# A change to a kernel

A Trainium2 kernel in raw Bass. Each change is traced through the code before it is run; then its result is given, and at the end why.

## The inputs

From the reference program:

~~~python
kernel_name = 'mk_seq_postln_d1_jaxref_r8_1ad984'
_drawn_inputs = setup_inputs
def setup_inputs(seed: int=0):
    np.random.seed(seed)
    _w = jnp.asarray
    def _L0_attn_setup():
        import jax, jax.numpy as jnp
        import numpy as np
        D_MODEL = 256
        N_HEADS = 32
        N_KV_HEADS = 8
        HEAD_DIM = D_MODEL // N_HEADS
        ROPE_BASE = 10000.0
        def _rope_cos_sin(seq_len, dtype):
            inv_freq = 1.0 / ROPE_BASE ** (jnp.arange(0, HEAD_DIM, 2, dtype=jnp.float32) / HEAD_DIM)
            t = jnp.arange(seq_len, dtype=jnp.float32)
            freqs = jnp.einsum('i,j->ij', t, inv_freq)
            emb = jnp.concatenate([freqs, freqs], axis=-1)
            return (jnp.cos(emb).astype(dtype), jnp.sin(emb).astype(dtype))
        def _rotate_half(x):
            x1, x2 = (x[..., :HEAD_DIM // 2], x[..., HEAD_DIM // 2:])
            return jnp.concatenate([-x2, x1], axis=-1)
        key = jax.random.key(seed)
        ks = jax.random.split(key, 5)
        B, S = (1, 256)
        x = jax.random.normal(ks[0], (B, S, D_MODEL), dtype=jnp.float32)
        sc = 1.0 / np.sqrt(D_MODEL)
        Wq = jax.random.normal(ks[1], (D_MODEL, D_MODEL), dtype=jnp.float32) * sc
        Wk = jax.random.normal(ks[2], (N_KV_HEADS * HEAD_DIM, D_MODEL), dtype=jnp.float32) * sc
        Wv = jax.random.normal(ks[3], (N_KV_HEADS * HEAD_DIM, D_MODEL), dtype=jnp.float32) * sc
        Wo = jax.random.normal(ks[4], (D_MODEL, D_MODEL), dtype=jnp.float32) * sc
        return {'x': x, 'Wq': Wq, 'Wk': Wk, 'Wv': Wv, 'Wo': Wo}
    _L0_attn_in = _L0_attn_setup()
    def _L0_ffn_setup():
        import jax, jax.numpy as jnp
        import numpy as np
        def _sparsify_2to4(h):
            B, S, I = h.shape
            g = h.reshape(B, S, I // 4, 4)
            a = jnp.abs(g)
            _, idx = jax.lax.top_k(a, 2)
            pos = jnp.arange(4)
            mask = (pos == idx[..., 0:1]) | (pos == idx[..., 1:2])
            return (g * mask.astype(g.dtype)).reshape(B, S, I)
        key = jax.random.key(seed)
        k1, k2, k3, k4 = jax.random.split(key, 4)
        B, S, H, I = (4, 256, 256, 1024)
        x = jax.random.normal(k1, (B, S, H), dtype=jnp.float32)
        w_gate = jax.random.normal(k2, (H, I), dtype=jnp.float32) / np.sqrt(H)
        w_up = jax.random.normal(k3, (H, I), dtype=jnp.float32) / np.sqrt(H)
        w_down = jax.random.normal(k4, (I, H), dtype=jnp.float32) / np.sqrt(I)
        return {'x': x, 'w_gate': w_gate, 'w_up': w_up, 'w_down': w_down}
    _L0_ffn_in = _L0_ffn_setup()
    _d = {'L0_attn_x': _L0_attn_in['x'], 'L0_attn_Wq': _L0_attn_in['Wq'], 'L0_attn_Wk': _L0_attn_in['Wk'], 'L0_attn_Wv': _L0_attn_in['Wv'], 'L0_attn_Wo': _L0_attn_in['Wo'], 'L0_ffn_w_gate': _L0_ffn_in['w_gate'], 'L0_ffn_w_up': _L0_ffn_in['w_up'], 'L0_ffn_w_down': _L0_ffn_in['w_down']}
    _x0 = _d['L0_attn_x']
    _d['L0_attn_x'] = jax.random.normal(jax.random.fold_in(jax.random.key(seed), 1), (8, 512, 256), dtype=_x0.dtype)
    del _x0
    return _d
def setup_inputs(seed=0):
    import zlib
    import numpy as np
    out = dict(_drawn_inputs(seed))
    spreads = {}
    factors = {}
    for name, (base, spread) in spreads.items():
        noise = np.random.default_rng([zlib.crc32(name.encode()), seed]).standard_normal(out[name].shape)
        drawn = base * np.exp(spread * noise) if base else spread * noise
        out[name] = jnp.asarray(drawn.astype(out[name].dtype))
    for name, factor in factors.items():
        out[name] = (out[name] * factor).astype(out[name].dtype)
    return out
~~~

## The kernel

This version passes the check below. Parts that the changes do not touch are left out, as marked.

~~~python
from contextlib import ExitStack
import numpy as np
import concourse.bass as bass
from concourse import mybir
F32 = mybir.dt.float32
BF16 = mybir.dt.bfloat16
ALU = mybir.AluOpType
ACT = mybir.ActivationFunctionType
AX = mybir.AxisListType
P = 128
B, S, D = 8, 512, 256
H, KV, HD = 32, 8, 8
I = 1024
TT = S // P
KC = D // P
QK = (H + KV) * HD
QKV = QK + KV * HD
GROUPS = H // 4
SLOTS = H
PARTS = 3
AUG = 96
# ... lines 22 to 24 left out
HALF = S // 2
WINDOW = (19, 3)
WO_AT, GU_AT, DN_AT = 0, 5, 17
# ... lines 28 to 37 left out
PT_ORDER = [(0, 0), (1, 0), (2, 0), (0, 2), (1, 2), (2, 2), (0, 1), (1, 1), (2, 1)]
LAG = {"A": 1, "M": 1, "B": 0, "F": -1}
ROPE_CHUNKS = ((0, P), (P, P), (2 * P, 32), (2 * P + 32, 32))
# ... lines 41 to 46 left out
class Batch:
    def __init__(self, first, r=None, stride=2):
        self.first, self.r, self.stride = first, r, stride
    def plus(self, n):
        return Batch(self.first + n, self.r, self.stride)
    @property
    def real(self):
        return self.r is not None or 0 <= self.first < B
    @property
    def parity(self):
        return self.first % 2
    def count(self, per, more):
        v = self.first * per + more
        return max(v, 0) if self.r is None else v + self.r * (self.stride * per)
    @property
    def index(self):
        return self.count(1, 0)
def mb_count(step, name):
    n = 0
    for stage in "AMBF":
        per = sum(1 for _, _, s in MB_USES if s == stage)
        b = step.plus(LAG[stage])
        n = n + (b.count(per, 0) if step.r is not None else per * min(max(b.first, 0), B))
    here = 0
    for _, use, stage in MB_USES:
        if step.plus(LAG[stage]).real:
            here += 1
        if use == name:
            return n + here
    raise KeyError(name)
class Unit:
    def __init__(self, batch, half):
        self.batch, self.half = batch, half
    @property
    def real(self):
        return self.batch.real
    def count(self, per, more):
        return self.batch.count(2 * per, per * self.half + more)
def units(step, slot):
    last, this = step.plus(-1), step
    for unit, at in ((Unit(last, 0), slot + SLOTS - WINDOW[0]), (Unit(last, 1), slot - WINDOW[1]),
# ... lines 88 to 95 stand in the diff
    return v if unit.batch.r is not None else min(max(v, 1), 20 * B)
def ma_free(unit, name):
    v = ma_count(unit, name) - 2
    return v if unit.batch.r is not None else max(v, 0)
def steps(eng):
# ... lines 101 to 107 left out
def layer_kernel(nc, x, xT, wqkv, wo, wg, wu, wd, ident, cos, sin, out):
    nc.disable_value_cache = True
    with ExitStack() as ctx:
        def sb(name, shape, dt=F32):
            return ctx.enter_context(nc.sbuf_tensor(name, shape, dt))
        def ps(name, shape, dt=F32):
            return ctx.enter_context(nc.psum_tensor(name, shape, dt))
        def sem(name):
            return ctx.enter_context(nc.semaphore(name))
        wqkv_sb = sb("wqkv_sb", [P, KC, QKV])
# ... lines 118 to 120 left out
        wd_sb = sb("wd_sb", [P, 8, D])
        id_f = sb("id_f", [P, P])
        id_b = sb("id_b", [P, P], BF16)
        cos_sb = sb("cos_sb", [P, TT, HD])
        sin_sb = sb("sin_sb", [P, TT, HD])
        half_neg = sb("half_neg", [P, 2])
# ... lines 127 to 133 stand in the diff
        k_stack = [sb(f"k_stack{n}", [P, KV, S], BF16) for n in range(2)]
        v_aug = [sb(f"v_aug{n}", [P, TT, KV, 32]) for n in range(2)]
        row_max = sb("row_max", [P, 2, 2, H // 2])
        max_rest = sb("max_rest", [P, 2, H // 2])
        neg_part = sb("neg_part", [P, 2, PARTS, H // 2], BF16)
        neg_T = sb("neg_T", [PARTS * H // 2, 2, HALF], BF16)
# ... lines 140 to 143 left out
        feat_T = sb("feat_T", [P, KC, HALF])
# ... lines 145 to 149 left out
        gate = sb("gate", [P, 2, 256])
        hid = sb("hid", [P, 8, HALF])
        mag = sb("mag", [P, 4, 256])
        beats = sb("beats", [P, 6, 256], BF16)
        wins = sb("wins", [P, 4, 256], BF16)
        ps_m = ps("ps_m", [P, 2, 512])
        ps_s = ps("ps_s", [P, 2, 512])
        ps_o = ps("ps_o", [P, 512])
# ... lines 158 to 174 stand in the diff
        aug_in = [sem("aug_in0"), sem("aug_in1")]
        st_ready = sem("st_ready")
        exp_done = sem("exp_done")
        pv_done = sem("pv_done")
        oT_copied = sem("oT_copied")
        recip_made = sem("recip_made")
        summed = [sem("summed1"), sem("summed2")]
        stat_made = [sem("stat_made1"), sem("stat_made2")]
        var_made = [sem("var_made1"), sem("var_made2")]
        rstd_made = [sem("rstd_made1"), sem("rstd_made2")]
        ln_done = [sem("ln_done1"), sem("ln_done2")]
        tanh_done = sem("tanh_done")
        gate_made = sem("gate_made")
        mag_made = sem("mag_made")
        compared = sem("compared")
        wins_made = sem("wins_made")
        sparse_made = sem("sparse_made")
        rot_step = sem("rot_step")
        neg_step = sem("neg_step")
        wins_step = sem("wins_step")
        v_zeroed = sem("v_zeroed")
# ... lines 196 to 201 stand in the diff
            sp.dma_start(xT_sb[:], xT[0]).then_inc(xT_in, 16)
            for dst, src in ((id_f, ident), (cos_sb, cos), (sin_sb, sin)):
# ... lines 204 to 220 stand in the diff
                if store:
                    sp.wait_ge(ln_done[1], unit.count(2, 2))
                    sp.dma_start(dram, xr[:, sl, :]).then_inc(out_done, 16)
                else:
                    sp.wait_ge(out_done, unit.count(16, -16))
                    sp.dma_start(xr[:, sl, :], dram).then_inc(x_in, 16)
            def move_maxima(step, b, q):
                sp.wait_ge(mb_read, mb_count(step, f"mt{q}"))
                hf, hh = q // 2, q % 2
                sp.dma_start(q_stack[b.parity][AUG:AUG + 3, 16 * hh:16 * hh + 16, HALF * hf:HALF * hf + HALF],
                             neg_T[:, q % 2, :]).then_inc(aug_in[q % 2], 16)
            for step in steps(sp):
                bA, bM, bB, bF = (step.plus(LAG[s]) for s in "AMBF")
                if bF.real:
                    move_x(Unit(bF, 1), False)
                if bA.plus(1).real:
                    sp.wait_ge(mb_filled, mb_count(step, "qkv3"))
                    sp.dma_start(xT_sb[:], xT[bA.plus(1).index]).then_inc(xT_in, 16)
                if bB.real:
# ... lines 240 to 258 stand in the diff
                    move_x(Unit(bF, 1), True)
                if bM.real:
                    move_maxima(step, bM, 0)
            sp.wait_ge(out_done, 32 * B)
        @block.tensor
        def _(pe):
            pe.wait_ge(early_in, 16 * 4)
# ... lines 266 to 274 stand in the diff
            def key_scores(step, slot, i):
                b = step.plus(LAG["B"])
                g, pair, kt, hf = key_tile(slot, i)
                n = 4 * slot + i
                head = 4 * g + 2 * pair
# ... lines 280 to 287 stand in the diff
                if quad == 0:
                    pe.wait_ge(v_built, b.count(1, 1))
                if quad % 4 == 0:
                    pe.wait_ge(oT_copied, b.count(8, quad // 4))
                pe.wait_ge(exp_done, b.count(128, 4 * quad + 4))
                for i in range(4):
                    g, pair, kt, hf = key_tile(quad, i)
                    mm = nc.tensor.matmul(ps_o[32 * i:32 * i + 32, :], v_aug[b.parity][:, kt, g, :],
# ... lines 296 to 302 stand in the diff
                    for t in range(2):
                        for h in range(2):
                            mm = nc.tensor.transpose(mb[:, (2 * t + h) * P:(2 * t + h + 1) * P],
                                                     oT_sb[:, (2 * h + t) * P:(2 * h + t + 1) * P], id_f[:])
                elif name.startswith("oT"):
                    half = int(name[2:])
                    pe.wait_ge(mb_read, mb_count(step, "ott7" if half else "ott3"))
                    for kc in range(KC):
                        for t in range(2):
                            mm = nc.tensor.transpose(mb[:, (2 * kc + t) * P:(2 * kc + t + 1) * P],
                                                     o_sb[:, t, kc * P:(kc + 1) * P], id_f[:])
                elif name.startswith("xT"):
                    half = int(name[2:])
                    pe.wait_ge(ln_done[0], Unit(b, half).count(2, 2))
                    for kc in range(KC):
                        for t in range(2):
                            mm = nc.tensor.transpose(mb[:, (2 * kc + t) * P:(2 * kc + t + 1) * P],
                                                     xr[:, 2 * half + t, kc * P:(kc + 1) * P], id_f[:])
                elif name.startswith("qkv"):
# ... lines 322 to 333 stand in the diff
                        for tt in range(TT):
                            mm = nc.tensor.transpose(mb_b[0:w, k * S + tt * P:k * S + (tt + 1) * P],
                                                     part[:, i, tt, c * P:c * P + w], id_b[:])
                else:
                    q = int(name[2:])
                    pe.wait_ge(neg_made, b.count(4, q + 1))
                    pe.sem_inc(passed, 1)
                    for qt in range(2):
                        mm = nc.tensor.transpose(mb_b[0:PARTS * H // 2, qt * P:(qt + 1) * P],
                                                 neg_part[:, qt, :, :].rearrange("p a h -> p (a h)"), id_b[:])
                mm.then_inc(mb_filled, 1)
            def project(step, unit, i):
                t, kc = i // 2, i % 2
                if i == 0:
# ... lines 348 to 354 stand in the diff
            def gate_up(step, unit, f, i):
                kc = i % 2
                if i == 0:
# ... lines 358 to 364 stand in the diff
                    mm.then_inc(ma_filled, 1)
            def down(unit, k):
# ... lines 367 to 374 stand in the diff
            for step in steps(pe):
                bM, bB = step.plus(LAG["M"]), step.plus(LAG["B"])
                for slot in range(SLOTS):
                    for i in range(4):
                        if bB.real:
# ... lines 380 to 395 left out
                    if bB.real and slot >= 1:
                        values(step, slot - 1)
                if bB.real:
                    values(step, SLOTS - 1)
# ... lines 400 to 407 stand in the diff
                if i == 0:
                    act.wait_ge(pv_done, b.count(32, slot - 1))
                act.wait_ge(st_ready, b.count(128, n + 1))
                nc.scalar.activation(prob[:, n % 8, :], ps_s[:, n % 2, :], ACT.Exp, scale=SCALE).then_inc(exp_done, 1)
            def output_copy(b, g, last_use):
                act.wait_ge(pv_done, b.count(32, 4 * g + 4))
                if last_use is not None:
                    act.wait_ge(mb_filled, last_use)
                nc.scalar.copy(oT_sb[:], ps_o[:]).then_inc(oT_copied, 1)
            def side(step, slot, i):
                for at, name, stage in MB_USES:
                    b = step.plus(LAG[stage])
                    if at != (slot, i) or not b.real or name.startswith("ott"):
                        continue
                    act.wait_ge(mb_filled, mb_count(step, name))
                    if name.startswith("qkv"):
                        tt = int(name[3:])
# ... lines 425 to 437 stand in the diff
                            cp = nc.scalar.copy(part_T[0:w, 2 * u:2 * u + len(chunks), :],
                                                mb_b[0:w, 0:len(chunks) * S].rearrange("p (k t) -> p k t", t=S))
                            cp.then_inc(mb_read, 1)
                        else:
                            nc.scalar.copy(part_T[0:P, 2 * u, :], mb_b[0:P, 0:S])
                            nc.scalar.copy(part_T[0:KV * HD, 2 * u + 1, :], mb_b[0:KV * HD, S:2 * S]).then_inc(mb_read, 1)
                    elif name.startswith("mt"):
# ... lines 445 to 447 left out
                        nc.scalar.copy(neg_T[:, q % 2, :], mb_b[0:n, 0:HALF]).then_inc(mb_read, 1)
                    else:
                        unit = Unit(b, int(name[2:]))
                        if name.startswith("xT"):
                            act.wait_ge(ma_filled, ma_count(unit, "wo"))
                        else:
                            act.wait_ge(ma_filled, ma_count(unit, "gu0") - 3 if unit.batch.r is not None else
                                        max(ma_count(unit, "gu0") - 3, 0))
                        nc.scalar.copy(feat_T[:].rearrange("p k t -> p (k t)"), mb[:, :]).then_inc(mb_read, 1)
            for step in steps(act):
                bB, bF = step.plus(LAG["B"]), step.plus(LAG["F"])
                for slot in range(SLOTS):
                    if slot == 1 and bF.real:
                        output_copy(bF, 7, mb_count(step.plus(-1), "ott6"))
                    if slot % 4 == 1 and slot >= 5 and bB.real:
                        g = slot // 4 - 1
                        prev = f"ott{g - 1}" if g else "ott7"
                        output_copy(bB, g, mb_count(step, prev) if g or bF.real else None)
                    for i in range(4):
                        if bB.real:
                            exps(step, slot, i)
                        for unit, at in units(step, slot):
# ... lines 470 to 476 stand in the diff
                                act.wait_ge(ma_read, ma_count(unit, f"gu{4 * t + 3}"))
# ... lines 478 to 491 stand in the diff
                head, qt = max_tile(n)
                q = n // 32
                if n % 32 == 0:
                    dve.wait_ge(neg_made, b.count(4, q - 1))
# ... lines 496 to 498 left out
            def normalise_group(step, b, name):
                g = int(name[3:])
                dve.wait_ge(mb_filled, mb_count(step, name))
                t = mb[:, :].rearrange("p (t i c) -> p t i c", t=2, i=8)
                nc.vector.reciprocal(recip[:], t[:, :, :, HD]).then_inc(recip_made, 1)
                dve.wait_ge(recip_made, b.count(8, g + 1))
                o = o_sb[:, :, 64 * (g % 4):64 * (g % 4) + 64].rearrange("p t (i d) -> p t i d", i=8)
                nc.vector.tensor_tensor(o, t[:, :, :, 0:HD], recip[:].unsqueeze(3).broadcast_to([P, 2, 8, HD]),
                                        ALU.mult).then_inc(mb_read, 1)
            def residual(unit, norm, name):
# ... lines 509 to 515 stand in the diff
                    nc.vector.bn_stats(stats[:, first + k, :], xr[:, first + k, :]).then_inc(summed[norm], 1)
                    dve.wait_ge(summed[norm], unit.count(2, k + 1))
                    dve.sem_inc(passed, 1)
                    nc.vector.bn_aggr(mv[:, first + k, :], stats[:, first + k, :]).then_inc(stat_made[norm], 1)
            def normalise(unit, norm):
                dve.wait_ge(rstd_made[norm], unit.count(1, 1))
                for tt in (2 * unit.half, 2 * unit.half + 1):
                    nc.vector.tensor_scalar(xr[:, tt, :], xr[:, tt, :], mv[:, tt, 0:1], rstd[:, tt:tt + 1],
# ... lines 524 to 530 stand in the diff
                nc.vector.scalar_tensor_tensor(out=hid[:, f, :], in0=g, scalar=0.5, in1=ma[:, bank, HALF:2 * HALF],
                                               op0=ALU.mult, op1=ALU.mult).then_inc(ma_read, 1)
            def compare(unit, t):
                dve.wait_ge(mag_made, unit.count(2, t + 1))
                dve.wait_ge(wins_made, unit.count(2, t))
# ... lines 536 to 539 left out
            def sparsify(unit, t):
                dve.wait_ge(wins_made, unit.count(2, t + 1))
                for j, (op, bound) in enumerate(((ALU.is_ge, 2.0), (ALU.is_ge, 1.0), (ALU.is_ge, 0.0), (ALU.is_le, 1.0))):
                    h = hid[:, 4 * t + j, :]
                    last = nc.vector.scalar_tensor_tensor(out=h, in0=wins[:, j, :], scalar=bound, in1=h,
                                                          op0=op, op1=ALU.mult)
# ... lines 546 to 551 stand in the diff
                            row_maximum(bB, 4 * (slot + LEAD) + i)
                        if slot >= H - LEAD and bM.real:
                            row_maximum(bM, 4 * (slot + LEAD - H) + i)
                        for at, name, stage in MB_USES:
                            b = step.plus(LAG[stage])
                            if at == (slot, i) and b.real and name.startswith("ott"):
                                if name == "ott0" and bF.real:
                                    dve.wait_ge(mb_filled, mb_count(step, "oT1"))
                                if name == "ott4":
                                    dve.wait_ge(mb_filled, mb_count(step, "oT0"))
                                normalise_group(step, b, name)
                        for unit, at in units(step, slot):
# ... lines 564 to 568 left out
                            if i == 1 and GU_AT < at <= GU_AT + 8:
                                swiglu(unit, at - GU_AT - 1)
                            if i == 1 and at in COMPARE_AT:
                                compare(unit, COMPARE_AT.index(at))
                            if i == 3 and at in SPARSE_AT:
# ... lines 574 to 580 stand in the diff
            for n in range(2):
                nc.gpsimd.memset(v_aug[n][:], 0.0).then_inc(v_zeroed, 1)
            nc.gpsimd.memset(half_neg[:], -0.5)
            pool.wait_ge(v_zeroed, 2)
            nc.gpsimd.memset(v_aug[0][:, :, :, HD:HD + 1], 1.0)
            nc.gpsimd.memset(v_aug[1][:, :, :, HD:HD + 1], 1.0).then_inc(consts_set, 1)
            pool.wait_ge(early_in, 16 * 4)
            def build_v(step, b):
                pool.wait_ge(mb_read, mb_count(step, "qkv3"))
                pool.wait_ge(pv_done, b.plus(-2).count(32, 32))
                pool.sem_inc(passed, 1)
                nc.gpsimd.tensor_copy(v_aug[b.parity][:, :, :, 0:HD],
                                      v_raw[:].rearrange("p t (k d) -> p t k d", d=HD)).then_inc(v_built, 1)
            def split_negated(b, q, last_transposed):
                m = row_max[:, q % 2]
                if last_transposed is not None:
                    pool.wait_ge(mb_filled, last_transposed)
                pool.wait_ge(maxed, b.count(128, 32 * (q + 1)))
                pool.sem_inc(passed, 1)
                k = 4 * q
                nc.gpsimd.tensor_scalar(neg_part[:, :, 0, :], m, -1.0, None, ALU.mult).then_inc(neg_step, 1)
                pool.wait_ge(neg_step, b.count(16, k + 1))
                nc.gpsimd.tensor_tensor(max_rest[:], m, neg_part[:, :, 0, :], ALU.add).then_inc(neg_step, 1)
                pool.wait_ge(neg_step, b.count(16, k + 2))
                pool.sem_inc(passed, 1)
                nc.gpsimd.tensor_scalar(neg_part[:, :, 1, :], max_rest[:], -1.0, None, ALU.mult).then_inc(neg_step, 1)
                pool.wait_ge(neg_step, b.count(16, k + 3))
                nc.gpsimd.tensor_tensor(max_rest[:], max_rest[:], neg_part[:, :, 1, :], ALU.add).then_inc(neg_step, 1)
                pool.wait_ge(neg_step, b.count(16, k + 4))
                pool.sem_inc(passed, 1)
                nc.gpsimd.tensor_scalar(neg_part[:, :, 2, :], max_rest[:], -1.0, None, ALU.mult).then_inc(neg_made, 1)
            def inverse_std(unit, norm):
                pool.wait_ge(stat_made[norm], unit.count(2, 2))
                pool.sem_inc(passed, 1)
                sl = slice(2 * unit.half, 2 * unit.half + 2)
# ... lines 616 to 658 stand in the diff
                m01, m23, m02, m13, m03, m12 = (beats[:, k, :] for k in range(6))
                nc.gpsimd.tensor_tensor(wins[:, 0, :], m02, m03, ALU.add)
                nc.gpsimd.tensor_tensor(wins[:, 1, :], m13, m12, ALU.add)
                nc.gpsimd.tensor_tensor(wins[:, 2, :], m02, m12, ALU.add)
                nc.gpsimd.tensor_tensor(wins[:, 3, :], m03, m13, ALU.add).then_inc(wins_step, 1)
# ... lines 664 to 667 left out
                nc.gpsimd.tensor_tensor(wins[:, 3, :], wins[:, 3, :], m23, ALU.add).then_inc(wins_made, 1)
            for step in steps(pool):
                bA, bM, bB = (step.plus(LAG[s]) for s in "AMB")
                for slot in range(SLOTS):
                    for unit, at in units(step, slot):
# ... lines 673 to 676 left out
                        if at == DN_AT + 4:
                            inverse_std(unit, 1)
                    if slot == 4 and bB.real:
                        split_negated(bB, 1, mb_count(step.plus(-1), "mt0"))
                    if slot in (12, 20) and bB.real:
# ... lines 682 to 692 stand in the diff
    x = np.asarray(L0_attn_x)
    wq = np.asarray(L0_attn_Wq).reshape(2, H // 2, HD, D).transpose(0, 2, 1, 3).reshape(H * HD, D)
    wk = np.asarray(L0_attn_Wk).reshape(2, KV // 2, HD, D).transpose(0, 2, 1, 3).reshape(KV * HD, D)
    wqkv = np.concatenate([wq, wk, np.asarray(L0_attn_Wv)], axis=0)
    def chunks(w):
# ... lines 698 to 724 left out
~~~

## The check

Each version is built for the chip and then run in the instruction-level simulator with its race detector on. The run must end, and the outputs must be finite and agree with the reference within bounds. A version can fail by a data race, a semaphore race, a deadlock, NaN or inf, wrong values, a read of memory that it has not written, or a refusal by the build. The simulator fills memory that was never written with NaN and refuses most reads of bytes that still belong to an earlier tile.

## Change 1, to the kernel above

~~~diff
--- before.py
+++ after.py
@@ -88,8 +88,10 @@
                      (Unit(this, 0), slot - WINDOW[0])):
         if unit.real:
             yield unit, at
-def ma_bank(name):
-    return {"wo": 1, "dn": 0}[name] if name in ("wo", "dn") else (int(name[2:]) + 1) % 2
+def ma_bank(unit, name):
+    if name == "dn":
+        return 1 if unit.batch.r is None and (unit.batch.first, unit.half) == (B - 1, 1) else 0
+    return 1 if name == "wo" else (int(name[2:]) + 1) % 2
 def ma_count(unit, name):
     at = {"wo": 0, "dn": 11}[name] if name in ("wo", "dn") else 2 + int(name[2:])
     v = unit.count(10, at)
@@ -127,7 +129,7 @@
         xT_sb = sb("xT_sb", [P, KC, S])
         qk_sb = sb("qk_sb", [P, TT, QK])
         v_raw = sb("v_raw", [P, TT, KV * HD])
-        rot_s = sb("rot_s", [P, TT, P])
+        rot_s = [sb(f"rot_s{n}", [P, TT, w]) for n, w in enumerate((P, 32))]
         part = sb("part", [P, PARTS, TT, QK], BF16)
         part_T = sb("part_T", [P, len(PT_ORDER), S], BF16)
         q_stack = [sb(f"q_stack{n}", [P, H, S], BF16) for n in range(2)]
@@ -158,17 +160,23 @@
         ma = ps("ma", [P, 2, 512])
         mb = ps("mb", [P, 512])
         mb_b = mb[:, :].bitcast(BF16)
+        def qkv_bank(b, tt):
+            return (mb, ps_o, ps_s[:, 0, :], ps_s[:, 1, :])[tt] if b.r is None and b.first == 0 else mb
         early_in = sem("early_in")
         weights_in = sem("weights_in")
         consts_set = sem("consts_set")
-        k_zeroed = sem("k_zeroed")
+        stack_set = [sem("stack_set0"), sem("stack_set1")]
+        zeroed = sem("zeroed")
         xT_in = sem("xT_in")
         x_in = sem("x_in")
         ma_filled, ma_read = sem("ma_filled"), sem("ma_read")
         mb_filled, mb_read = sem("mb_filled"), sem("mb_read")
         v_built = sem("v_built")
         parts_made = sem("parts_made")
-        stack_lo, stack_hi = sem("stack_lo"), sem("stack_hi")
+        first_q = sem("first_q")
+        first_q_step = sem("first_q_step")
+        first_k_step = sem("first_k_step")
+        stack_in = [sem("stack_in0"), sem("stack_in1")]
         scored = sem("scored")
         maxed = sem("maxed")
         neg_made = sem("neg_made")
@@ -196,6 +204,32 @@
         passed = sem("passed")
         out_done = sem("out_done")
         block = ctx.enter_context(nc.Block())
+        def rotate(eng, ops, chunk, done, n):
+            off, w = ROPE_CHUNKS[chunk]
+            q = qk_sb[:, :, off:off + w].rearrange("p t (d h) -> p t d h", d=HD)
+            heads = w // HD
+            s = rot_s[chunk // 2][:, :, 0:w].rearrange("p t (d h) -> p t d h", d=HD)
+            c_ = cos_sb[:].unsqueeze(3).broadcast_to([P, TT, HD, heads])
+            s_ = sin_sb[:].unsqueeze(3).broadcast_to([P, TT, HD, heads])
+            eng.wait_ge(done, n)
+            ops.tensor_tensor(s[:, :, 0:4], q[:, :, 4:8], s_[:, :, 0:4], ALU.mult)
+            ops.tensor_tensor(s[:, :, 4:8], q[:, :, 0:4], s_[:, :, 4:8], ALU.mult).then_inc(done, 1)
+            eng.wait_ge(done, n + 1)
+            ops.tensor_tensor(q, q, c_, ALU.mult).then_inc(done, 1)
+            eng.wait_ge(done, n + 2)
+            ops.tensor_tensor(q, q, s, ALU.add).then_inc(done, 1)
+        def split(eng, ops, cols, done, n, made):
+            q = qk_sb[:, :, cols]
+            for i in range(PARTS):
+                eng.wait_ge(done, n + 2 * i)
+                eng.sem_inc(passed, 1)
+                cast = ops.tensor_copy(part[:, i, :, cols], q)
+                if i == PARTS - 1:
+                    cast.then_inc(made, 1)
+                    break
+                cast.then_inc(done, 1)
+                eng.wait_ge(done, n + 2 * i + 1)
+                ops.tensor_tensor(q, q, part[:, i, :, cols], ALU.subtract).then_inc(done, 1)
         @block.sync
         def _(sp):
             sp.dma_start(wqkv_sb[:], wqkv).then_inc(early_in, 16)
@@ -204,17 +238,16 @@
                 sp.dma_start(dst[:], src).then_inc(early_in, 16)
             for dst, src in ((wo_sb, wo), (wg_sb, wg), (wu_sb, wu), (wd_sb, wd)):
                 sp.dma_start(dst[:], src).then_inc(weights_in, 16)
-            def scatter(b, chunk, half, done):
-                par = b.parity
+            def send_q(b, half, i):
+                for j in range(PARTS):
+                    row = 24 * i + 8 * j
+                    sp.dma_start(q_stack[b.parity][row:row + 8, 16 * half:16 * half + 16, :],
+                                 part_T[:, PT_ORDER.index((i, half)), :]).then_inc(stack_in[half], 16)
+            def send_k(b, half, j):
                 for i in range(PARTS):
-                    for j in range(PARTS):
-                        row = 24 * i + 8 * j
-                        src = part_T[:, PT_ORDER.index((i, chunk)), :]
-                        sp.dma_start(q_stack[par][row:row + 8, 16 * half:16 * half + 16, :],
-                                     src).then_inc(done, 16)
-                        src = part_T[32 * half:32 * half + 32, PT_ORDER.index((j, 2)), :]
-                        sp.dma_start(k_stack[par][row:row + 8, 4 * half:4 * half + 4, :],
-                                     src).then_inc(done, 16)
+                    row = 24 * i + 8 * j
+                    sp.dma_start(k_stack[b.parity][row:row + 8, 4 * half:4 * half + 4, :],
+                                 part_T[32 * half:32 * half + 32, PT_ORDER.index((j, 2)), :]).then_inc(stack_in[half], 16)
             def move_x(unit, store):
                 sl = slice(2 * unit.half, 2 * unit.half + 2)
                 dram = (out if store else x)[unit.batch.index].rearrange("(t p) d -> p t d", p=P)[:, sl, :]
@@ -240,19 +273,32 @@
                     move_maxima(step, bB, 1)
                 if bF.real:
                     move_x(Unit(bF, 0), True)
+                if bA.real:
+                    if bA.first < 2 and bA.r is None:
+                        sp.wait_ge(stack_set[bA.first], 1 + bA.first)
+                    sp.wait_ge(pv_done, bA.plus(-2).count(32, 32))
+                    sp.wait_ge(mb_read, mb_count(step, "pT0"))
+                    send_q(bA, 0, 0)
+                    send_q(bA, 0, 1)
+                    sp.wait_ge(mb_read, mb_count(step, "pT1"))
+                    send_q(bA, 0, 2)
+                    send_k(bA, 0, 0)
+                    sp.wait_ge(mb_read, mb_count(step, "pT2"))
+                    send_k(bA, 0, 1)
+                    send_k(bA, 0, 2)
                 if bB.real:
                     move_maxima(step, bB, 2)
                 if bA.real:
-                    if bA.first < 2 and bA.r is None:
-                        sp.wait_ge(consts_set, 3)
-                    sp.wait_ge(pv_done, bA.plus(-2).count(32, 32))
-                    sp.wait_ge(mb_read, mb_count(step, "pT2"))
-                    scatter(bA, 0, 0, stack_lo)
+                    for j in range(PARTS):
+                        send_k(bA, 1, j)
                 if bB.real:
                     move_x(Unit(bB, 0), False)
                 if bA.real:
+                    sp.wait_ge(mb_read, mb_count(step, "pT3"))
+                    send_q(bA, 1, 0)
+                    send_q(bA, 1, 1)
                     sp.wait_ge(mb_read, mb_count(step, "pT4"))
-                    scatter(bA, 1, 1, stack_hi)
+                    send_q(bA, 1, 2)
                 if bB.real:
                     move_maxima(step, bB, 3)
                 if bF.real:
@@ -266,9 +312,9 @@
             def max_scores(b, n):
                 head, qt = max_tile(n)
                 if n == 0:
-                    pe.wait_ge(stack_lo, b.count(288, 288))
+                    pe.wait_ge(stack_in[0], b.count(288, 288))
                 if n == 32:
-                    pe.wait_ge(stack_hi, b.count(288, 288))
+                    pe.wait_ge(stack_in[1], b.count(288, 288))
                 pe.wait_ge(maxed, b.count(128, n - 1))
                 nc.tensor.matmul(ps_m[:, n % 2, :], q_stack[b.parity][0:AUG, head, qt * P:(qt + 1) * P],
                                  k_stack[b.parity][0:AUG, head // 4, :], start=True, stop=True).then_inc(scored, 1)
@@ -280,8 +326,8 @@
                 if slot % 8 == 0 and i == 0:
                     pe.wait_ge(aug_in[slot // 8 % 2], b.count(32, 16 * (slot // 16 + 1)))
                 pe.wait_ge(exp_done, b.count(128, n - 1))
-                nc.tensor.matmul(ps_s[:, n % 2, :], k_stack[b.parity][:, g, kt * P:(kt + 1) * P],
-                                 q_stack[b.parity][:, head:head + 2, HALF * hf:HALF * hf + HALF],
+                nc.tensor.matmul(ps_s[:, n % 2, :], k_stack[b.parity][0:AUG + 3, g, kt * P:(kt + 1) * P],
+                                 q_stack[b.parity][0:AUG + 3, head:head + 2, HALF * hf:HALF * hf + HALF],
                                  start=True, stop=True).then_inc(st_ready, 1)
             def values(step, quad):
                 b = step.plus(LAG["B"])
@@ -296,7 +342,10 @@
                                           prob[:, (4 * quad + i) % 8, :], start=(kt == 0), stop=(kt == 3))
                 mm.then_inc(pv_done, 1)
             def side_mb(step, name, b):
-                pe.wait_ge(mb_read, mb_count(step, name) - 1)
+                if name.startswith("qkv") and b.r is None and b.first == 0:
+                    pass
+                else:
+                    pe.wait_ge(mb_read, mb_count(step, name) - 1)
                 if name.startswith("ott"):
                     g = int(name[3:])
                     pe.wait_ge(oT_copied, b.count(8, g + 1))
@@ -322,12 +371,15 @@
                     tt = int(name[3:])
                     pe.wait_ge(xT_in, b.count(16, 16))
                     for kc in range(KC):
-                        mm = nc.tensor.matmul(mb[:, 0:QKV], xT_sb[:, kc, tt * P:(tt + 1) * P], wqkv_sb[:, kc, :],
+                        mm = nc.tensor.matmul(qkv_bank(b, tt)[:, 0:QKV], xT_sb[:, kc, tt * P:(tt + 1) * P], wqkv_sb[:, kc, :],
                                               start=(kc == 0), stop=(kc == KC - 1))
                 elif name.startswith("pT"):
                     u = int(name[2:])
-                    pe.wait_ge(consts_set, 3)
-                    pe.wait_ge(parts_made, b.count(1, 1))
+                    pe.wait_ge(consts_set, 2)
+                    if not (b.r is None and b.first == 0) or u > 0:
+                        pe.wait_ge(parts_made, b.count(1, 1))
+                    if b.r is None and b.first == 0:
+                        pe.wait_ge(first_q, 1 if u < 3 else 2)
                     pe.sem_inc(passed, 1)
                     for k, (i, c) in enumerate(PT_ORDER[2 * u:2 * u + 2]):
                         w = P if c < 2 else KV * HD
@@ -348,7 +400,7 @@
                     pe.wait_ge(weights_in, 16 * 4)
                     pe.wait_ge(ma_read, ma_free(unit, "wo"))
                     pe.wait_ge(mb_read, mb_count(step, f"oT{unit.half}"))
-                mm = nc.tensor.matmul(ma[:, ma_bank("wo"), t * D:(t + 1) * D], feat_T[:, kc, t * P:(t + 1) * P],
+                mm = nc.tensor.matmul(ma[:, ma_bank(unit, "wo"), t * D:(t + 1) * D], feat_T[:, kc, t * P:(t + 1) * P],
                                       wo_sb[:, kc, :], start=(kc == 0), stop=(kc == KC - 1))
                 if i == 3:
                     mm.then_inc(ma_filled, 1)
@@ -358,7 +410,7 @@
                     pe.wait_ge(ma_read, ma_free(unit, f"gu{f}"))
                 if f == 0 and i == 0:
                     pe.wait_ge(mb_read, mb_count(step, f"xT{unit.half}"))
-                mm = nc.tensor.matmul(ma[:, ma_bank(f"gu{f}"), (i // 2) * HALF:(i // 2 + 1) * HALF],
+                mm = nc.tensor.matmul(ma[:, ma_bank(unit, f"gu{f}"), (i // 2) * HALF:(i // 2 + 1) * HALF],
                                       (wg_sb, wu_sb)[i // 2][:, kc, f, :],
                                       feat_T[:, kc, :], start=(kc == 0), stop=(kc == KC - 1))
                 if i == 3:
@@ -367,8 +419,9 @@
                 t, n = k // 8, k % 8
                 if k == 0:
                     pe.wait_ge(ma_read, ma_free(unit, "dn"))
-                    pe.wait_ge(sparse_made, unit.count(2, 2))
-                mm = nc.tensor.matmul(ma[:, ma_bank("dn"), t * D:(t + 1) * D], hid[:, n, t * P:(t + 1) * P],
+                if k in (0, 4):
+                    pe.wait_ge(sparse_made, unit.count(2, k // 4 + 1))
+                mm = nc.tensor.matmul(ma[:, ma_bank(unit, "dn"), t * D:(t + 1) * D], hid[:, n, t * P:(t + 1) * P],
                                       wd_sb[:, n, :], start=(n == 0), stop=(n == 7))
                 if k == 15:
                     mm.then_inc(ma_filled, 1)
@@ -400,8 +453,6 @@
         @block.scalar
         def _(act):
             act.wait_ge(early_in, 16 * 4)
-            nc.scalar.mul(q_stack[1][:].bitcast(F32).rearrange("p h t -> p (h t)"),
-                          id_f[:, 0:1].broadcast_to([P, H * S // 2]), 0.0).then_inc(consts_set, 1)
             def exps(step, slot, i):
                 b = step.plus(LAG["B"])
                 n = 4 * slot + i
@@ -425,13 +476,13 @@
                         if tt == 0:
                             act.wait_ge(parts_made, b.count(1, 0))
                             act.wait_ge(v_built, b.count(1, 0))
-                        nc.scalar.copy(v_raw[:, tt, :], mb[:, QK:QKV])
-                        nc.scalar.copy(qk_sb[:, tt, :], mb[:, 0:QK]).then_inc(mb_read, 1)
+                        nc.scalar.copy(v_raw[:, tt, :], qkv_bank(b, tt)[:, QK:QKV])
+                        nc.scalar.copy(qk_sb[:, tt, :], qkv_bank(b, tt)[:, 0:QK]).then_inc(mb_read, 1)
                     elif name.startswith("pT"):
                         u = int(name[2:])
                         if u == 0:
-                            act.wait_ge(stack_lo, b.count(288, 0))
-                            act.wait_ge(stack_hi, b.count(288, 0))
+                            act.wait_ge(stack_in[0], b.count(288, 0))
+                            act.wait_ge(stack_in[1], b.count(288, 0))
                         chunks = PT_ORDER[2 * u:2 * u + 2]
                         if len({c < 2 for _, c in chunks}) == 1:
                             w = P if chunks[0][1] < 2 else KV * HD
@@ -470,7 +521,7 @@
                             if i == 0 and GU_AT < at <= GU_AT + 8:
                                 f = at - GU_AT - 1
                                 act.wait_ge(ma_filled, ma_count(unit, f"gu{f}"))
-                                nc.scalar.activation(gate[:, f % 2, :], ma[:, ma_bank(f"gu{f}"), 0:HALF], ACT.Tanh,
+                                nc.scalar.activation(gate[:, f % 2, :], ma[:, ma_bank(unit, f"gu{f}"), 0:HALF], ACT.Tanh,
                                                      scale=0.5).then_inc(tanh_done, 1)
                             if i == 3 and at in MAG_AT:
                                 t = MAG_AT.index(at)
@@ -478,14 +529,15 @@
                                 act.wait_ge(compared, unit.count(2, t))
                                 nc.scalar.activation(mag[:], hid[:, 4 * t:4 * t + 4, :], ACT.Abs).then_inc(mag_made, 1)
                         side(step, slot, i)
+                    if step.r is None and step.first == -1 and slot == 16:
+                        nc.scalar.mul(q_stack[1][:].bitcast(F32).rearrange("p h t -> p (h t)"),
+                                      id_f[:, 0:1].broadcast_to([P, H * S // 2]), 0.0).then_inc(stack_set[1], 1)
         @block.vector
         def _(dve):
-            for n in range(2):
-                nc.vector.memset(k_stack[n][:].bitcast(F32), 0.0).then_inc(k_zeroed, 1)
-            dve.wait_ge(k_zeroed, 2)
-            for n in range(2):
-                nc.vector.memset(k_stack[n][AUG:AUG + 3, :, :], 1.0)
+            nc.vector.memset(k_stack[0][:].bitcast(F32), 0.0).then_inc(zeroed, 1)
             nc.vector.memset(q_stack[0][:].bitcast(F32), 0.0)
+            dve.wait_ge(zeroed, 1)
+            nc.vector.memset(k_stack[0][AUG:AUG + 3, :, :], 1.0).then_inc(stack_set[0], 1)
             dve.wait_ge(early_in, 16 * 4)
             nc.vector.tensor_copy(id_b[:], id_f[:]).then_inc(consts_set, 1)
             def row_maximum(b, n):
@@ -509,7 +561,7 @@
                 dve.wait_ge(ma_filled, ma_count(unit, name))
                 first = 2 * unit.half
                 sl = xr[:, first:first + 2, :]
-                nc.vector.tensor_tensor(sl, ma[:, ma_bank(name), :].rearrange("p (k d) -> p k d", k=2), sl,
+                nc.vector.tensor_tensor(sl, ma[:, ma_bank(unit, name), :].rearrange("p (k d) -> p k d", k=2), sl,
                                         ALU.add).then_inc(ma_read, 1)
                 dve.wait_ge(ma_read, ma_count(unit, name))
                 for k in range(2):
@@ -524,7 +576,7 @@
                                             ALU.subtract, ALU.mult).then_inc(ln_done[norm], 1)
             def swiglu(unit, f):
                 dve.wait_ge(tanh_done, unit.count(8, f + 1))
-                g, bank = gate[:, f % 2, :], ma_bank(f"gu{f}")
+                g, bank = gate[:, f % 2, :], ma_bank(unit, f"gu{f}")
                 nc.vector.scalar_tensor_tensor(out=g, in0=g, scalar=1.0, in1=ma[:, bank, 0:HALF],
                                                op0=ALU.add, op1=ALU.mult).then_inc(gate_made, 1)
                 dve.wait_ge(gate_made, unit.count(8, f + 1))
@@ -546,6 +598,14 @@
                 last.then_inc(sparse_made, 1)
             for step in steps(dve):
                 bM, bB, bF = (step.plus(LAG[s]) for s in "MBF")
+                if step.r is None and step.first == -1:
+                    dve.wait_ge(mb_read, mb_count(step, "qkv3"))
+                    for half in range(2):
+                        rotate(dve, nc.vector, half, first_q_step, 7 * half)
+                        split(dve, nc.vector, slice(P * half, P * half + P), first_q_step, 7 * half + 3, first_q)
+                    nc.vector.memset(k_stack[1][:].bitcast(F32), 0.0).then_inc(zeroed, 1)
+                    dve.wait_ge(zeroed, 2)
+                    nc.vector.memset(k_stack[1][AUG:AUG + 3, :, :], 1.0).then_inc(stack_set[1], 1)
                 for slot in range(SLOTS):
                     for i in range(4):
                         if slot < H - LEAD and bB.real:
@@ -574,7 +634,7 @@
                                 sparsify(unit, SPARSE_AT.index(at))
                             if i == 1 and at == DN_AT + 4:
                                 residual(unit, 1, "dn")
-                            if i == 1 and at == DN_AT + 5:
+                            if i == 1 and at == DN_AT + 7:
                                 normalise(unit, 1)
         @block.gpsimd
         def _(pool):
@@ -616,43 +676,6 @@
                 nc.gpsimd.tensor_scalar(var_eps[:, sl], mv[:, sl, 1], EPS, None, ALU.add).then_inc(var_made[norm], 1)
                 pool.wait_ge(var_made[norm], unit.count(1, 1))
                 nc.gpsimd.tensor_tensor(rstd[:, sl], var_eps[:, sl], half_neg[:], ALU.pow).then_inc(rstd_made[norm], 1)
-            def rotate(step, b, k):
-                if k == 0:
-                    pool.wait_ge(mb_read, mb_count(step, "qkv3"))
-                off, w = ROPE_CHUNKS[k]
-                q = qk_sb[:, :, off:off + w].rearrange("p t (d h) -> p t d h", d=HD)
-                heads = w // HD
-                s = rot_s[:, :, 0:w].rearrange("p t (d h) -> p t d h", d=HD)
-                c_ = cos_sb[:].unsqueeze(3).broadcast_to([P, TT, HD, heads])
-                s_ = sin_sb[:].unsqueeze(3).broadcast_to([P, TT, HD, heads])
-                n = 3 * k
-                if n > 0:
-                    pool.wait_ge(rot_step, b.count(16, n))
-                nc.gpsimd.tensor_tensor(s[:, :, 0:4], q[:, :, 4:8], s_[:, :, 0:4], ALU.mult)
-                nc.gpsimd.tensor_tensor(s[:, :, 4:8], q[:, :, 0:4], s_[:, :, 4:8], ALU.mult).then_inc(rot_step, 1)
-                pool.wait_ge(rot_step, b.count(16, n + 1))
-                nc.gpsimd.tensor_tensor(q, q, c_, ALU.mult).then_inc(rot_step, 1)
-                pool.wait_ge(rot_step, b.count(16, n + 2))
-                nc.gpsimd.tensor_tensor(q, q, s, ALU.add).then_inc(rot_step, 1)
-            def split(step, b):
-                if not (b.r is None and b.first == 0):
-                    pool.wait_ge(mb_filled, mb_count(step.plus(-1), "pT4"))
-                n = 12
-                pool.wait_ge(rot_step, b.count(16, n))
-                pool.sem_inc(passed, 1)
-                for i in range(PARTS):
-                    cast = nc.gpsimd.tensor_copy(part[:, i], qk_sb[:])
-                    if i == PARTS - 1:
-                        cast.then_inc(parts_made, 1)
-                        break
-                    cast.then_inc(rot_step, 1)
-                    n += 1
-                    pool.wait_ge(rot_step, b.count(16, n))
-                    nc.gpsimd.tensor_tensor(qk_sb[:], qk_sb[:], part[:, i], ALU.subtract).then_inc(rot_step, 1)
-                    n += 1
-                    pool.wait_ge(rot_step, b.count(16, n))
-                    pool.sem_inc(passed, 1)
-                assert n == 16
             def count_wins(unit, t):
                 pool.wait_ge(compared, unit.count(2, t + 1))
                 pool.wait_ge(sparse_made, unit.count(2, t))
@@ -682,11 +705,22 @@
                         split_negated(bB, slot // 8 + 1, mb_count(step, f"mt{slot // 8}"))
                     if slot == 28 and bM.real:
                         split_negated(bM, 0, mb_count(step, "mt3") if bB.real else None)
-                    if bA.real and 3 <= slot < 3 + len(ROPE_CHUNKS):
-                        rotate(step, bA, slot - 3)
-                    if bA.real and slot == 7:
-                        split(step, bA)
-                        build_v(step, bA)
+                    if bA.real and slot == 3:
+                        pool.wait_ge(mb_read, mb_count(step, "qkv3"))
+                    if bA.real and bA.r is None and bA.first == 0:
+                        if slot == 3:
+                            rotate(pool, nc.gpsimd, 2, first_k_step, 0)
+                            rotate(pool, nc.gpsimd, 3, first_k_step, 3)
+                            split(pool, nc.gpsimd, slice(2 * P, QK), first_k_step, 6, parts_made)
+                            build_v(step, bA)
+                    elif bA.real:
+                        n = bA.plus(-1).count(16, 0)
+                        if 3 <= slot < 3 + len(ROPE_CHUNKS):
+                            rotate(pool, nc.gpsimd, slot - 3, rot_step, n + 3 * (slot - 3))
+                        if slot == 7:
+                            pool.wait_ge(mb_filled, mb_count(step.plus(-1), "pT4"))
+                            split(pool, nc.gpsimd, slice(0, QK), rot_step, n + 12, parts_made)
+                            build_v(step, bA)
 def kernel(L0_attn_x, L0_attn_Wq, L0_attn_Wk, L0_attn_Wv, L0_attn_Wo, L0_ffn_w_gate, L0_ffn_w_up, L0_ffn_w_down):
     import concourse.bacc as _bacc
     from concourse.bass_utils import run_bass_kernel_spmd as _run
~~~

### Trace

1. Hunks in order.
 - `ma_bank(unit, name)`: bank 1 for the last unit's `dn`.
 - `rot_s` becomes two tensors, widths P and 32.
 - `qkv_bank` spreads batch 0's four projections over `mb`, `ps_o` and both `ps_s` banks.
 - Semaphores: `stack_set`, `zeroed`, `first_q`, `first_q_step`, `first_k_step`, `stack_in` replace `k_zeroed`, `stack_lo`, `stack_hi`.
 - Shared `rotate` and `split` are added.
 - `scatter` becomes `send_q` and `send_k`, issued earlier and in pieces.
 - PE waits `stack_in`; key scores contract over 99 rows; `qkv` fills of batch 0 skip `mb_read`; `pT` waits change; `down` waits at k = 0 and 4.
 - ACT zeroes `q_stack[1]` at slot 16 of step -1. DVE zeroes `k_stack[1]` after rotating and splitting batch 0's Q columns. Pool keeps K columns for batch 0.
 - The second `normalise` moves from DN_AT+5 to DN_AT+7.

2. `ma` banks. For unit u the counts are wo 10u (bank 1), dn of u-1 10u+1 (bank 0), gu0 10u+2 (bank 1), up to gu7 10u+9 (bank 0). An ordinary `dn` has count 10u+11 and frees at 10u+9, exactly gu7's read. For u = 15, gu7 is 159 and dn clips to 160, so `ma_free` is 158. Bank 0 would race with gu7's read once the full sparse wait is gone. Bank 1 was last used by gu6, count 158, so the wait covers it. `project`, `gate_up`, tanh, `residual` and `swiglu` all pass the unit. The clipping path already relies on `r is None` for that batch.

3. `down`. k = 0..3 read `hid[:, 0:4]`, made by the first sparsify; k = 4 waits for count 2 before n = 4..7. k = 8..15 follow on the same queue. Nothing is read early.

4. Operands and space. `rot_s` grows by 4*32*4 = 512 bytes per partition, a small growth. The contraction 0:99 starts at partition 0. Rows 72..95 are zero, 96..98 of K are ones and of Q come from `neg_T`; dropping 99..127 drops zeros. The memset starting at partition 96 was legal before in the same form.

5. Are batch 0's `qkv` banks safe without `mb_read`? QKV = 384 fp32 = 1536 bytes, within one bank. `mb_count(step,"qkv0")` is 1, each fill goes to a different bank, and ACT waits for 1, 2, 3, 4 on `mb_filled` and reads through the same helper. A PE write of one of these fills and an ACT read of another never share a bank. `pT0` reuses `mb` after `mb_read` >= 4. Batch 0's scores and values touch `ps_s` and `ps_o` only in step 0, later on PE than that wait. The first matmul in each bank has `start` set, so stale bits do no harm.

6. DVE rotation. It waits `mb_read` >= 4. Half 0: wait 0, increments to 1, 2, 3. `split` with n = 3: cast 4, subtract 5, cast 6, subtract 7, wait 7, last cast raises `first_q` to 1. Half 1 begins at 7, reaches 10, then 14, and `first_q` becomes 2. Each read of a result has a wait, including the same-engine ones, which the Trainium skill's VectorE page requires. The second write to `rot_s[0]` is after the wait for 7.

7. Pool in batch 0. Chunks 2 and 3 use `rot_s[1]`, counts 0..3 and 3..6; `split` starts at 6 and ends with `parts_made` = 1 after waiting for 10. Columns 256:320 are disjoint from DVE's 0:256, in `qk_sb` and in `part`. The GPSIMD cores do not act as a barrier, but all operands keep their partitions and waits stand between dependent steps.

8. Do the transposes see complete parts? `pT0` takes (0,0), (1,0): Q columns 0:128, `first_q` >= 1. `pT1` and `pT2` use K parts and also wait `parts_made`. `pT3` and `pT4` use columns 128:256 and wait `first_q` >= 2. `consts_set` now totals 2, DVE plus Pool, matching its wait.

9. ACT refills `qk_sb` for batch 1 after `parts_made` >= 1, which covers only Pool's part. DVE's part is covered through ACT's own earlier `pT3`: it waited for a fill that waited `first_q` >= 2. Pool's first write of `rot_s[0]` comes after `qkv3` of batch 1, hence after the same point. Closed by that chain.

10. Later batches. n = 16(b-1); rotations end at n+12, the split waits to n+16, giving 16 increments per batch. Batch 1 starts at 0, batch 2 at 16, batch 7 at 96. `mb_count(step.plus(-1), "pT4")` guards `part`; the old exception for batch 0 is unnecessary because that branch is separate.

11. Stack initialisation. `stack_set[0]` comes from the last DVE memset, after the `q_stack[0]` memset on a strict FIFO. SP waits 1 for batch 0. `stack_set[1]` receives one from ACT and one from DVE, and SP waits 2 for batch 1. ACT's zeroing does not wait for any send, so no cycle. `zeroed` is 1 then 2.

12. Sends. `pT0` supplies indices 0, 1; `pT1` 2, 3; `pT2` 4, 5; `pT3` 6, 7; `pT4` 8. Each send follows the read that makes its index. Rows are as before. Each half gets 9 + 9 DMAs, 288, matching PE and ACT waits; ACT waits for both before overwriting `part_T`. All waits take the full total, so partial DMA increments cannot satisfy them.

13. Can SP's new order deadlock? `move_maxima(bB, 2)` now follows waits for `pT0`..`pT2`, and PE at slot 16 waits for that transfer. A cycle forms if `pT2` is placed at or after slot 16 on PE. The `MB_USES` positions are left out. Printed lines show Pool making the parts from slot 7 and `pT4` already preceding `move_maxima(bB, 3)`, needed at slot 24; five transposes in that span leave room for `pT2` before 16. No printed line proves the cycle or excludes it.

14. Later `normalise`. Half 0 lands at slot 11, half 1 at slot 27. SP's stores wait `ln_done[1]`. Half 0 is reloaded before its work at slot 19 of the same step; half 1 next step from slot 3. The `out_done` wait orders each reload after its store.

15. Weighing. Banks, counts and the moved initialisation close. The riskiest new access is ACT's refill of `qk_sb` after DVE's split, closed by `pe.wait_ge(first_q, 1 if u < 3 else 2)`. The remaining risk is the unseen slot of `pT2` against SP's order, a possible deadlock. The forecast is a pass.

Verdict before the run: it passes the check (chance of passing: 83 in 100).

### Result

The version passed the check.

## Why change 1 passed

A near version failed with a data race:

~~~text
PsumBankConflict: PSUM bank conflict (core 0): PE WRITE(ma) and the earlier Activation READ(ma) both use PSUM bank 5, partitions 0-31, and nothing orders them: the earlier instruction is Activation instruction #1424 and engine PE is only synchronized with Activation instructions through #1423.
Prior Instruction I-16519 : ACT Activation wait:S[ma_filled]>=159 out=[dt.float32@gate_set+256:[[512, 128], [1, 256]]] in=[dt.float32@ma_set:[[1024, 128], [1, 256]], 0, 0.5, 0] func=ActivationFunctionType.Tanh  update:S[tanh_done]++1
[cut]
~~~

From that version to this one (the hunks that bear on the fault; 4 others are left out):

~~~diff
--- before.py
+++ after.py
@@ -89,6 +89,8 @@
         if unit.real:
             yield unit, at
-def ma_bank(name):
-    return {"wo": 1, "dn": 0}[name] if name in ("wo", "dn") else (int(name[2:]) + 1) % 2
+def ma_bank(unit, name):
+    if name == "dn":
+        return 1 if unit.batch.r is None and (unit.batch.first, unit.half) == (B - 1, 1) else 0
+    return 1 if name == "wo" else (int(name[2:]) + 1) % 2
 def ma_count(unit, name):
     at = {"wo": 0, "dn": 11}[name] if name in ("wo", "dn") else 2 + int(name[2:])
@@ -420,5 +422,5 @@
                 if k in (0, 4):
                     pe.wait_ge(sparse_made, unit.count(2, k // 4 + 1))
-                mm = nc.tensor.matmul(ma[:, ma_bank("dn"), t * D:(t + 1) * D], hid[:, n, t * P:(t + 1) * P],
+                mm = nc.tensor.matmul(ma[:, ma_bank(unit, "dn"), t * D:(t + 1) * D], hid[:, n, t * P:(t + 1) * P],
                                       wd_sb[:, n, :], start=(n == 0), stop=(n == 7))
                 if k == 15:
@@ -560,5 +562,5 @@
                 first = 2 * unit.half
                 sl = xr[:, first:first + 2, :]
-                nc.vector.tensor_tensor(sl, ma[:, ma_bank(name), :].rearrange("p (k d) -> p k d", k=2), sl,
+                nc.vector.tensor_tensor(sl, ma[:, ma_bank(unit, name), :].rearrange("p (k d) -> p k d", k=2), sl,
                                         ALU.add).then_inc(ma_read, 1)
                 dve.wait_ge(ma_read, ma_count(unit, name))
~~~

The easiest place to break was the bank of the last unit's down projection. For unit (7, 1), gu6 has count 158 in bank 1 and gu7 has 159 in bank 0. `dn` would be 161, and `min(max(v, 1), 20 * B)` clips it to 160, so `ma_free` gives 158. That wait covers gu6's readers but not gu7's. Every earlier unit u has `dn` at 10u+11 and waits for 10u+9, which is its own gu7.

The original kernel used bank 0 here as well. It was protected by `pe.wait_ge(sparse_made, unit.count(2, 2))`, which is 32 for this unit and follows every gate read. The change starts k = 0 at 31, which covers the sparsified `hid` of f = 0..3 but not gu7's reads.

The near version kept `dn` in bank 0. Its message names ACT's Tanh with `S[ma_filled]>=159`, which is gu7, against a PE write to `ma`. The PE instruction is cut from the message; it is likely the `dn` matmul at k = 0. The line `return 1 if unit.batch.r is None and (unit.batch.first, unit.half) == (B - 1, 1) else 0` moves that write to the bank the wait for 158 frees. `residual` reads through the same helper.

The deciding rule is one bank, two engines, no order between them. The message states it, and the Trainium skill's PSUM page agrees.

On a chip. No chip run of this version is shown, and a pass in the simulator leaves that open.

The trace in hindsight. The forecast was right. Step 2 decided it: it recounted 159, 160 and 158, said that bank 0 "would race with gu7's read once the full sparse wait is gone", and closed this with bank 1. The near version's run shows exactly that. Step 13 rested on the left-out `MB_USES` positions and guessed that five transposes "leave room for `pT2` before 16"; the passing run settles that no deadlock occurs there. Step 15 ranked the refill of `qk_sb` as riskiest, though the near version broke at the bank of step 2; its closing chain through `first_q` still holds.

To carry over. When a change splits or weakens one wait, recount what the neighbouring waits cover at the last trip, above all where a count is clipped: a buffer or bank may have been protected only by the removed part. Check then that the writer and every reader choose the same bank.
